# A change to a kernel

A Trainium2 kernel in Tile for eight cores. Each change is traced through the code before it is run; then its result is given, and at the end why.

## The inputs

From the reference program:

~~~python
kernel_name = 'mk_recurrent_d1_jaxref_r8_7c90e2'
~~~

The reference program's inputs, by name, type and shape, before any split over the cores:

~~~text
L0_attn_x: bfloat16 [4, 1024, 256]
L0_attn_q_w: bfloat16 [256, 256]
L0_attn_q_b: bfloat16 [256]
L0_attn_k_w: bfloat16 [256, 256]
L0_attn_k_b: bfloat16 [256]
L0_attn_v_w: bfloat16 [256, 256]
L0_attn_v_b: bfloat16 [256]
L0_attn_o_w: bfloat16 [256, 256]
L0_attn_o_b: bfloat16 [256]
L0_ffn_gate_w: bfloat16 [256, 8]
L0_ffn_fc1_w: bfloat16 [8, 256, 256]
L0_ffn_fc1_b: bfloat16 [8, 256]
L0_ffn_fc2_w: bfloat16 [8, 256, 256]
L0_ffn_fc2_b: bfloat16 [8, 256]
L0_ffn_alpha: bfloat16 [8]
~~~

## The kernel

This version passes the check below.

~~~python
from contextlib import ExitStack
import concourse.bass as bass
from concourse import mybir
F32 = mybir.dt.float32
BF16 = mybir.dt.bfloat16
U32 = mybir.dt.uint32
ACTF = mybir.ActivationFunctionType
ALU = mybir.AluOpType
ENG = mybir.EngineType
SHIFT = 38.0
EPS = 1e-5
def input_shard_spec():
    return {"L0_attn_x": (("core_a", "core_b"), None, None)}
def kernel(tc, ins, outs):
    nc = tc.nc
    out = outs[0]
    x = ins["L0_attn_x"]
    with ExitStack() as st:
        st.enter_context(nc.allow_low_precision(reason="bf16 operands, fp32 accumulation"))
        st.enter_context(nc.allow_non_contiguous_dma(reason="small bias loads"))
        sb = st.enter_context(tc.sbuf_pool(name="sb", bufs=1))
        wk = st.enter_context(tc.sbuf_pool(name="wk", bufs=2))
        lnp = st.enter_context(tc.sbuf_pool(name="lnp", bufs=4))
        pb = st.enter_context(tc.sbuf_pool(name="pb", bufs=5))
        big = st.enter_context(tc.psum_pool(name="big", bufs=3))
        sm = st.enter_context(tc.psum_pool(name="sm", bufs=1))
        dram = st.enter_context(tc.tile_pool(name="dr", bufs=1, space=bass.MemoryType.DRAM))
        st.enter_context(tc.manual_schedule(
            engines={ENG.PE, ENG.Activation, ENG.DVE, ENG.Pool, ENG.SP}))
        xr = x[0].rearrange("(j p) d -> p j d", p=128)
        xa = sb.tile([128, 8, 256], BF16, name="xa")
        wnat = {n: sb.tile([128, 2, 256], BF16, name=f"w{n}n") for n in "qkvo"}
        qraw = sb.tile([1, 4, 4, 16], BF16, name="qraw")
        kraw = sb.tile([1, 4, 4, 16], BF16, name="kraw")
        vcol = sb.tile([128, 2], BF16, name="vcol")
        obraw = sb.tile([1, 256], BF16, name="obraw")
        qA = sb.tile([128, 4, 4, 32], BF16, name="qA")
        kA = sb.tile([128, 4, 4, 32], BF16, name="kA")
        qR = sb.tile([128, 128], BF16, name="qR")
        kR = sb.tile([128, 128], BF16, name="kR")
        gwt = sb.tile([128, 2, 8], BF16, name="gwt")
        f1 = sb.tile([128, 8, 2, 256], BF16, name="f1")
        f2 = sb.tile([128, 8, 2, 256], BF16, name="f2")
        fb1 = sb.tile([128, 8, 2], BF16, name="fb1")
        alp = sb.tile([128, 8], BF16, name="alp")
        def load_x(eng, t):
            js = slice(2 * t, 2 * t + 2)
            eng.dma_start(out=xa[:, js, :], in_=xr[:, js, :])
        def load_w(eng, n):
            eng.dma_start(
                out=wnat[n][:],
                in_=ins[f"L0_attn_{n}_w"][:, :].rearrange("(c p) d -> p c d", p=128),
            )
        def load_f(eng, t_, n, e):
            eng.dma_start(
                out=t_[:, e : e + 4],
                in_=ins[f"L0_ffn_{n}_w"][e : e + 4].rearrange("e (c p) i -> p e c i", p=128),
            )
        epst = sb.tile([128, 1], F32, name="epst")
        nc.vector.memset(epst[:], EPS)
        dum = sb.tile([128, 1], F32, name="dum")
        nc.scalar.activation(out=dum[:], in_=epst[:], func=ACTF.Sqrt, bias=epst[:])
        load_x(nc.sync, 0)
        load_w(nc.sync, "q")
        load_x(nc.sync, 1)
        load_w(nc.sync, "k")
        nc.sync.dma_start(
            out=qraw[:], in_=ins["L0_attn_q_b"][:].rearrange("(o t g d) -> o t g d", o=1, t=4, g=4)
        )
        nc.sync.dma_start(
            out=kraw[:], in_=ins["L0_attn_k_b"][:].rearrange("(o t g d) -> o t g d", o=1, t=4, g=4)
        )
        load_x(nc.sync, 2)
        load_x(nc.sync, 3)
        load_w(nc.sync, "v")
        nc.sync.dma_start(
            out=gwt[:], in_=ins["L0_ffn_gate_w"][:, :].rearrange("(c p) e -> p c e", p=128)
        )
        def iota(ap, pat, base=0, cm=0):
            nc.gpsimd.iota(ap, pat, base=base, channel_multiplier=cm,
                           allow_small_or_imprecise_dtypes=True)
        pidx = sb.tile([128, 1], F32, name="pidx")
        idc = sb.tile([128, 128], F32, name="idc")
        jlo = sb.tile([128, 128], F32, name="jlo")
        irow = sb.tile([33, 128], F32, name="irow")
        thr = sb.tile([128, 1], F32, name="thr")
        par = sb.tile([128, 8], F32, name="par")
        mhalf = sb.tile([128, 4], F32, name="mhalf")
        hsrc = sb.tile([128, 2], F32, name="hsrc")
        wqT = sb.tile([128, 2, 16, 32], BF16, name="wqT")
        wkT = sb.tile([128, 2, 16, 32], BF16, name="wkT")
        VA = sb.tile([128, 8, 16, 32], BF16, name="VA")
        ones = sb.tile([128, 128], BF16, name="ones")
        cmb = sb.tile([128, 4, 32], BF16, name="cmb")
        cT = sb.tile([128, 4, 128], BF16, name="cT")
        fb2 = sb.tile([128, 256], BF16, name="fb2")
        obr = sb.tile([128, 256], BF16, name="obr")
        ident = sb.tile([128, 128], BF16, name="ident")
        hv = sb.tile([128, 1], F32, name="hv")
        perm = sb.tile([128, 128], BF16, name="perm")
        mA = sb.tile([128, 2, 128], BF16, name="mA")
        mB = sb.tile([128, 2, 64], BF16, name="mB")
        iota(pidx[:], [[0, 1]], cm=1)
        iota(idc[:], [[1, 128]])
        iota(jlo[:, 0:64], [[2, 64]])
        iota(jlo[:, 64:128], [[2, 64]], base=1)
        nc.gpsimd.memset(wqT[:], 0.0)
        nc.vector.memset(hsrc[:, 0:1], 0.0)
        nc.vector.memset(hsrc[:, 1:2], 1.0)
        nc.vector.memset(mhalf[:], -0.5)
        warmt = sb.tile([128, 512], BF16, name="warmt")
        nc.vector.memset(warmt[:], 0.0)
        nc.vector.memset(qA[:], 0.0)
        nc.vector.memset(kA[:], 0.0)
        nc.vector.memset(qR[:], 0.0)
        nc.vector.memset(kR[:], 0.0)
        nc.vector.memset(qR[0:1, :], 1.0)
        nc.vector.memset(kR[0:1, :], 1.0)
        nc.vector.memset(qA[0:1, :, :, 0:1], 1.0)
        nc.vector.memset(qA[0:1, :, :, 18:19], 1.0)
        nc.vector.memset(qA[32:33, :, :, 17:18], 1.0)
        nc.vector.memset(kA[0:1, :, :, 17:18], 1.0)
        nc.vector.memset(kA[0:1, :, :, 18:19], -SHIFT)
        nc.vector.memset(kA[32:33, :, :, 0:1], -1.0)
        nc.vector.tensor_scalar(out=ident[:], in0=idc[:], scalar1=pidx[:], scalar2=None,
                                op0=ALU.is_equal)
        iota(irow[:], [[2, 128]])
        nc.gpsimd.memset(wkT[:], 0.0)
        nc.gpsimd.memset(VA[:, :, :, 0:1], 1.0)
        nc.gpsimd.memset(VA[:, :, :, 17:32], 0.0)
        for g in range(4):
            iota(thr[32 * g : 32 * g + 32, :], [[0, 1]], cm=4)
        iota(par[:], [[1, 8]])
        nc.gpsimd.memset(ones[:], 1.0)
        nc.gpsimd.memset(cmb[:], 0.0)
        nc.gpsimd.memset(cT[:], 0.0)
        nc.gpsimd.memset(fb2[:], 0.0)
        nc.gpsimd.memset(obr[:], 0.0)
        every = sb.tile([128, 4, 8, 256], BF16, name="every")
        cc = st.enter_context(
            tc.collective(replica_groups=[list(range(8))], shared_outs=[every[:]], sems=3)
        )
        pid = nc.partition_id()
        h = pid % 2
        xo = sb.tile([128, 4, 256], BF16, name="xo")
        xor = x[0].rearrange("(t p h) d -> h p t d", t=4, p=128, h=2)
        nc.sync.dma_start(out=xo[:], in_=xor[bass.ds(h, 1)][0])
        load_f(nc.sync, f1, "fc1", 0)
        nc.sync.dma_start(out=vcol[:], in_=ins["L0_attn_v_b"][:].rearrange("(c p) -> p c", p=128))
        nc.sync.dma_start(out=obraw[:], in_=ins["L0_attn_o_b"][:].partition_broadcast(1))
        nc.sync.dma_start(
            out=fb1[:], in_=ins["L0_ffn_fc1_b"][:, :].rearrange("e (c p) -> p e c", p=128)
        )
        load_f(nc.sync, f1, "fc1", 4)
        nc.sync.dma_start(out=alp[:], in_=ins["L0_ffn_alpha"][:].partition_broadcast(128))
        load_w(nc.sync, "o")
        nc.sync.dma_start(out=fb2[0:8, :], in_=ins["L0_ffn_fc2_b"][:, :])
        load_f(nc.sync, f2, "fc2", 0)
        load_f(nc.sync, f2, "fc2", 4)
        def c_perm():
            nc.vector.tensor_copy(out=hv[:], in_=hsrc[:, bass.ds(h, 1)])
            nc.vector.tensor_scalar(out=jlo[:, 0:64], in0=jlo[:, 0:64], scalar1=hv[:],
                                    scalar2=None, op0=ALU.add)
            nc.vector.tensor_scalar(out=jlo[:, 64:128], in0=jlo[:, 64:128], scalar1=hv[:],
                                    scalar2=None, op0=ALU.subtract)
            nc.vector.tensor_scalar(out=perm[:], in0=jlo[:], scalar1=pidx[:], scalar2=None,
                                    op0=ALU.is_equal)
        def c_rows():
            nc.vector.tensor_copy(out=qR[32:33, :], in_=jlo[32:33, :])
            nc.vector.tensor_scalar(out=kR[32:33, :], in0=irow[32:33, :], scalar1=hv[32:33, :],
                                    scalar2=None, op0=ALU.add)
            nc.vector.tensor_copy(out=qA[0:1, :, :, 1:17], in_=qraw[:])
            nc.vector.tensor_scalar(out=kA[0:1, :, :, 1:17], in0=kraw[:], scalar1=0.25,
                                    scalar2=None, op0=ALU.mult)
        def mask_consts():
            for b in range(2):
                thb = sb.tile([128, 1], F32, name=f"thb{b}")
                nc.vector.tensor_scalar(out=thb[:], in0=thr[:], scalar1=2.0 * b, scalar2=hv[:],
                                        op0=ALU.add, op1=ALU.add)
                nc.vector.tensor_scalar(out=mB[:, b, :], in0=jlo[:, 0:64], scalar1=thb[:],
                                        scalar2=None, op0=ALU.is_equal)
                nc.vector.tensor_scalar(out=mA[:, b, :], in0=jlo[:], scalar1=thb[:],
                                        scalar2=-1.0e30, op0=ALU.is_gt, op1=ALU.mult)
        CQ = sb.tile([128, 4, 128], F32, name="CQ")
        CK = sb.tile([128, 4, 128], F32, name="CK")
        def cq_ck():
            for A, r, C, tag in ((qA, qR, CQ, "mm"), (kA, kR, CK, "oacc")):
                cp = sm.tile([128, 4, 128], F32, name=tag, tag=tag)
                for T in range(4):
                    nc.tensor.matmul(out=cp[:, T, :], lhsT=A[:, T].rearrange("o g d -> o (g d)"),
                                     rhs=r[:], start=True, stop=True)
                nc.scalar.activation(out=C[:], in_=cp[:], func=ACTF.Copy)
        wvT = sb.tile([128, 2, 256], BF16, name="wvT")
        woT = sb.tile([128, 2, 256], BF16, name="woT")
        def wtrans(n):
            tag = "mm" if n in "qo" else "oacc"
            ps = sm.tile([128, 2, 256], BF16, name=tag, tag=tag)
            for oc in range(2):
                for kc in range(2):
                    nc.tensor.transpose(
                        out=ps[:, kc, oc * 128 : (oc + 1) * 128],
                        in_=wnat[n][:, oc, kc * 128 : (kc + 1) * 128],
                        identity=ident[:],
                    )
            return ps
        def wev(n, ps):
            if n in "qk":
                nc.scalar.activation(
                    out=(wqT if n == "q" else wkT)[:, :, :, 1:17],
                    in_=ps[:].rearrange("p c (h d) -> p c h d", d=16),
                    func=ACTF.Copy, scale=1.0 if n == "q" else 0.25,
                )
            else:
                nc.scalar.activation(out=(wvT if n == "v" else woT)[:], in_=ps[:], func=ACTF.Copy)
        def fold_bias():
            bp = sm.tile([1, 256], F32, name="mm", tag="mm")
            for kc in range(2):
                nc.tensor.matmul(out=bp[:], lhsT=vcol[:, kc : kc + 1], rhs=woT[:, kc, :],
                                 start=kc == 0, stop=kc == 1)
            nc.vector.tensor_tensor(out=obr[0:1, :], in0=bp[:], in1=obraw[:], op=ALU.add)
        xn = sb.tile([128, 8, 256], BF16, name="xn")
        xnT = sb.tile([128, 2, 8, 128], BF16, name="xnT")
        QT = sb.tile([128, 4, 8, 128], BF16, name="QT")
        KT = sb.tile([128, 4, 4, 128], BF16, name="KT")
        lnb = {}
        def ln_stats(t):
            st6 = lnp.tile([128, 2, 6], F32, name="st6")
            mv = lnp.tile([128, 2, 2], F32, name="mv")
            rs = lnp.tile([128, 2], F32, name="rs")
            for i in range(2):
                nc.vector.bn_stats(out=st6[:, i, :], in_=xa[:, 2 * t + i, :])
            for i in range(2):
                nc.vector.bn_aggr(out=mv[:, i, :], in_=st6[:, i, :])
            nc.scalar.activation(out=rs[:], in_=mv[:, :, 1], func=ACTF.Sqrt, bias=epst[:])
            lnb[t] = (mv, rs)
        def ln_apply(t):
            mv, rs = lnb[t]
            nc.vector.reciprocal(out=rs[:], in_=rs[:])
            for i in range(2):
                nc.vector.tensor_scalar(
                    out=xn[:, 2 * t + i, :], in0=xa[:, 2 * t + i, :], scalar1=mv[:, i, 0:1],
                    scalar2=rs[:, i : i + 1], op0=ALU.subtract, op1=ALU.mult,
                )
        def trans(t):
            ps = big.tile([128, 2, 2, 128], F32, name="big", tag="big")
            for kc in range(2):
                for i in range(2):
                    nc.tensor.matmul(
                        out=ps[:, kc, i, :], lhsT=xn[:, 2 * t + i, kc * 128 : (kc + 1) * 128],
                        rhs=perm[:], start=True, stop=True,
                    )
            nc.scalar.activation(out=xnT[:, :, 2 * t : 2 * t + 2, :], in_=ps[:], func=ACTF.Copy)
        qps = {}
        kvs = {}
        def q_mm(t):
            qp = qps[t] = big.tile([128, 4, 256], F32, name="big", tag="big")
            for T in range(4):
                for kc in range(2):
                    nc.tensor.matmul(
                        out=qp[:, T, :], lhsT=wqT[:, kc, 4 * T : 4 * T + 4, :],
                        rhs=xnT[:, kc, 2 * t : 2 * t + 2, :], start=kc == 0, stop=kc == 1,
                    )
        def q_ev(t):
            nc.vector.tensor_tensor(
                out=QT[:, :, 2 * t : 2 * t + 2, :],
                in0=qps[t][:].rearrange("p t (j c) -> p t j c", j=2),
                in1=CQ[:].unsqueeze(2).to_broadcast([128, 4, 2, 128]), op=ALU.add)
        def kv_mm(t):
            kv = kvs[t] = big.tile([128, 2, 512], F32, name="big", tag="big")
            kp = kv[:, 0].rearrange("p (t c) -> p t c", t=4)
            for T in range(4):
                for kc in range(2):
                    nc.tensor.matmul(
                        out=kp[:, T, :], lhsT=wkT[:, kc, 4 * T : 4 * T + 4, :],
                        rhs=xnT[:, kc, 2 * t : 2 * t + 2, 0:64], start=kc == 0, stop=kc == 1,
                    )
            vp = kv[:, 1].rearrange("p (j c) -> p j c", j=2)
            for i in range(2):
                for kc in range(2):
                    nc.tensor.matmul(
                        out=vp[:, i, :], lhsT=xnT[:, kc, 2 * t + i, :], rhs=wvT[:, kc, :],
                        start=kc == 0, stop=kc == 1,
                    )
        def k_ev(t):
            nc.vector.tensor_tensor(
                out=KT[:, :, t, :], in0=kvs[t][:, 0].rearrange("p (t c) -> p t c", t=4),
                in1=CK[:], op=ALU.add)
        def v_ev(t):
            nc.scalar.activation(
                out=VA[:, 2 * t : 2 * t + 2, :, 1:17],
                in_=kvs[t][:, 1].rearrange("p (j h d) -> p j h d", j=2, d=16), func=ACTF.Copy)
        def warm(n):
            wp = big.tile([128, 2, 512], F32, name="big", tag="big")
            for i in range(n):
                nc.tensor.matmul(out=wp[:, 0, :], lhsT=warmt[:, 0:128], rhs=warmt[:],
                                 start=True, stop=True)
        xoT = sb.tile([128, 2, 512], BF16, name="xoT")
        G = sb.tile([128, 8, 512], BF16, name="G")
        fb1f = sb.tile([128, 8, 2], F32, name="fb1f")
        def router_pe():
            ps = big.tile([128, 2, 512], F32, name="big", tag="big")
            for kc in range(2):
                for J in range(8):
                    nc.tensor.matmul(
                        out=ps[:, kc, 64 * J : 64 * J + 64],
                        lhsT=xa[:, J, kc * 128 : (kc + 1) * 128], rhs=perm[:, 0:64],
                        start=True, stop=True)
            nc.scalar.activation(out=xoT[:], in_=ps[:], func=ACTF.Copy)
        def router_lg():
            lgp = sm.tile([128, 5, 8], F32, name="mm", tag="mm")
            for t in range(4):
                for kc in range(2):
                    nc.tensor.matmul(out=lgp[:, t, :], lhsT=xoT[:, kc, 128 * t : 128 * t + 128],
                                     rhs=gwt[:, kc, :], start=kc == 0, stop=kc == 1)
            for kc in range(2):
                nc.tensor.matmul(out=lgp[:, 4, :], lhsT=ones[:], rhs=gwt[:, kc, :],
                                 start=kc == 0, stop=kc == 1)
            return lgp
        def fb1c():
            nc.vector.tensor_copy(out=fb1f[:], in_=fb1[:])
        def router_stats():
            st2 = sb.tile([128, 4, 6], F32, name="st2")
            mv2 = sb.tile([128, 4, 2], F32, name="mv2")
            rs2 = sb.tile([128, 4], F32, name="rs2")
            for t in range(4):
                nc.vector.bn_stats(out=st2[:, t, :], in_=xo[:, t, :])
            for t in range(4):
                nc.vector.bn_aggr(out=mv2[:, t, :], in_=st2[:, t, :])
            nc.vector.tensor_scalar(out=rs2[:], in0=mv2[:, :, 1], scalar1=EPS, scalar2=None,
                                    op0=ALU.add)
            nc.gpsimd.tensor_tensor(out=rs2[:], in0=rs2[:], in1=mhalf[:], op=ALU.pow)
            return mv2, rs2
        def router_dve(lgp, rst):
            mv2, rs2 = rst
            gs = sb.tile([128, 8], F32, name="gs")
            nc.vector.tensor_copy(out=gs[:], in_=lgp[:, 4, :])
            lg = sb.tile([128, 4, 8], F32, name="lg")
            nmg = sb.tile([128, 4, 8], F32, name="nmg")
            bc = [128, 4, 8]
            nc.gpsimd.tensor_tensor(out=nmg[:], in0=gs[:].unsqueeze(1).to_broadcast(bc),
                                    in1=mv2[:, :, 0:1].to_broadcast(bc), op=ALU.mult)
            nc.vector.tensor_tensor(out=lg[:], in0=lgp[:, 0:4, :], in1=nmg[:], op=ALU.subtract)
            return lg, rs2, bc
        def router_dve1(r):
            lg, rs2, bc = r
            nc.vector.tensor_tensor(out=lg[:], in0=lg[:],
                                    in1=rs2[:].unsqueeze(2).to_broadcast(bc), op=ALU.mult)
            mx = sb.tile([128, 4, 8], F32, name="mx")
            mi = sb.tile([128, 4, 8], U32, name="mi")
            for t in range(4):
                nc.vector.max(out=mx[:, t, :], in_=lg[:, t, :])
            for t in range(4):
                nc.vector.max_index(out=mi[:, t, :], in_max=mx[:, t, :], in_values=lg[:, t, :])
            mif = sb.tile([128, 4, 2], F32, name="mif")
            nc.vector.tensor_copy(out=mif[:], in_=mi[:, :, 0:2])
            dl = sb.tile([128, 4], F32, name="dl")
            ex = sb.tile([128, 4], F32, name="ex")
            w12 = sb.tile([128, 4, 2], F32, name="w12")
            nc.gpsimd.tensor_tensor(out=dl[:], in0=mx[:, :, 1], in1=mx[:, :, 0], op=ALU.subtract)
            oh = sb.tile([128, 4, 2, 8], F32, name="oh")
            bc4 = [128, 4, 2, 8]
            nc.vector.tensor_tensor(
                out=oh[:], in0=par[:].unsqueeze(1).unsqueeze(1).to_broadcast(bc4),
                in1=mif[:].unsqueeze(3).to_broadcast(bc4), op=ALU.is_equal)
            return lg, oh, dl, ex, w12, bc, bc4
        def router_exp(r):
            nc.scalar.activation(out=r[3][:], in_=r[2][:], func=ACTF.Tanh, scale=0.5)
        def router_dve2(r):
            lg, oh, dl, ex, w12, bc, bc4 = r
            for k in range(2):
                nc.gpsimd.tensor_scalar(out=w12[:, :, k], in0=ex[:], scalar1=k - 0.5, scalar2=0.5,
                                        op0=ALU.mult, op1=ALU.add)
            nc.gpsimd.tensor_tensor(out=oh[:], in0=oh[:],
                                    in1=w12[:].unsqueeze(3).to_broadcast(bc4), op=ALU.mult)
            nc.gpsimd.tensor_tensor(out=lg[:], in0=oh[:, :, 0, :], in1=oh[:, :, 1, :], op=ALU.add)
            nc.gpsimd.tensor_tensor(out=cmb[:, :, 0:8], in0=lg[:],
                                    in1=alp[:].unsqueeze(1).to_broadcast(bc), op=ALU.mult)
        def router_out():
            cps = sm.tile([32, 4, 128], BF16, name="mm", tag="mm")
            for t in range(4):
                nc.tensor.transpose(out=cps[:, t, :], in_=cmb[:, t, :], identity=ident[:])
            nc.vector.tensor_copy(out=cT[0:32], in_=cps[:])
            cd = dram.tile([8, 512], BF16, name="cd")
            nc.sync.dma_start(out=cd[:], in_=cT[0:8].rearrange("p t c -> p (t c)"))
            for e in range(0, 8, 4):
                nc.sync.dma_start(out=G[:, e : e + 4], in_=cd[e : e + 4, :].partition_broadcast(128))
        hT = sb.tile([128, 8, 2, 512], BF16, name="hT")
        def ffn1(e):
            hp = big.tile([128, 2, 512], F32, name="big", tag="big")
            for ic in range(2):
                for kc in range(2):
                    nc.tensor.matmul(
                        out=hp[:, ic, :], lhsT=f1[:, e, kc, ic * 128 : (ic + 1) * 128],
                        rhs=xnT[:, kc, :, 0:64], start=kc == 0, stop=kc == 1,
                    )
            for ic in range(2):
                nc.scalar.activation(out=hT[:, e, ic, :], in_=hp[:, ic, :], func=ACTF.Gelu,
                                     bias=fb1f[:, e, ic : ic + 1])
        def hmul(e):
            nc.vector.tensor_tensor(
                out=hT[:, e], in0=hT[:, e], in1=G[:, e].unsqueeze(1).to_broadcast([128, 2, 512]),
                op=ALU.mult)
        gt = sb.tile([128, 4, 256], F32, name="gt")
        def ffn2(a):
            box = {}
            def first(i):
                if i == 0:
                    box["fp"] = sm.tile([128, 2, 256], F32, name="mm", tag="mm")
                nc.tensor.matmul(out=box["fp"][:, i, :], lhsT=cT[:, 2 * a + i, :], rhs=fb2[:],
                                 start=i == 0, stop=False, skip_group_check=True)
            def mid(i, e, ic):
                c = 128 * (2 * a + i)
                nc.tensor.matmul(
                    out=box["fp"][:, i, :], lhsT=hT[:, e, ic, c : c + 128], rhs=f2[:, e, ic, :],
                    start=False, stop=e == 7 and ic == 1, skip_group_check=True)
            def last():
                th = wk.tile([128, 2, 256], F32, name="th")
                nc.scalar.activation(out=th[:], in_=box["fp"][:], func=ACTF.Tanh, scale=0.5)
                nc.vector.scalar_tensor_tensor(out=gt[:, 2 * a : 2 * a + 2, :], in0=th[:],
                                               scalar=1.0, in1=box["fp"][:], op0=ALU.add,
                                               op1=ALU.mult)
            l = [lambda i=i: first(i) for i in range(2)]
            for e in range(8):
                for ic in range(2):
                    for i in range(2):
                        l.append(lambda i=i, e=e, ic=ic: mid(i, e, ic))
            l.append(last)
            return l
        oaccs = {}
        Ps = {}
        aTs = {}
        def qk_exp(t, J):
            imm = float(128 * J - 256 * t)
            odd = J == 2 * t + 1
            w = 64 if odd else 128
            lo = 128 - w
            P = pb.tile([128, 4, 4, 128], BF16, name="P")
            Ps[t, J] = P
            for gp in range(2):
                s = big.tile([128, 2, 512], F32, name="big", tag="big")
                for T in range(4):
                    for g2 in range(2):
                        g = 2 * gp + g2
                        nc.tensor.matmul(
                            out=s[:, g2, T * w : T * w + w],
                            lhsT=QT[32 * g : 32 * g + 32, T, J, :],
                            rhs=KT[32 * g : 32 * g + 32, T, t, lo:128],
                            start=T == 0, stop=T == 3 and J < 2 * t,
                            tile_position=(32 * g, 0), skip_group_check=True,
                        )
                if J >= 2 * t:
                    for b in range(2):
                        for g2 in range(2):
                            g = 2 * gp + g2
                            nc.tensor.matmul(
                                out=s[:, g2, 0 : 4 * w].rearrange(
                                    "p (t c) -> p t c", t=4)[:, :, 0:64],
                                lhsT=mA[32 * g : 32 * g + 32, b, :],
                                rhs=mB[32 * g : 32 * g + 32, b, :].unsqueeze(1).to_broadcast(
                                    [32, 4, 64]),
                                start=False, stop=b == 1,
                                tile_position=(32 * g, 0), skip_group_check=True,
                            )
                nc.scalar.activation(
                    out=P[:, 2 * gp : 2 * gp + 2, :, lo:128],
                    in_=s[:, :, 0 : 4 * w].rearrange("p g (t c) -> p g t c", t=4),
                    func=ACTF.Exp, bias=imm)
        def pv(t, J):
            if J == 0:
                oaccs[t] = sm.tile([128, 4, 128], F32, name="oacc", tag="oacc")
            P = Ps.pop((t, J))
            lo = 64 if J == 2 * t + 1 else 0
            for T in range(4):
                for g in range(4):
                    nc.tensor.matmul(
                        out=oaccs[t][32 * g : 32 * g + 32, T, lo:128],
                        lhsT=VA[:, J, 4 * T + g, :], rhs=P[:, g, T, lo:128],
                        start=J == 0 and T == 0, stop=J == 2 * t + 1,
                        tile_position=(0, 32 * g), skip_group_check=True)
        def ev_o(t):
            os_ = wk.tile([128, 4, 128], BF16, name="os")
            nc.vector.tensor_copy(out=os_[:], in_=oaccs[t][:])
            return os_
        def norm(os_):
            tp = sm.tile([128, 4, 4, 32], BF16, name="oacc", tag="oacc")
            for T in range(4):
                nc.tensor.transpose(out=tp[:, T].rearrange("p g d -> p (g d)"), in_=os_[:, T, :],
                                    identity=ident[:])
            rc = wk.tile([128, 4, 4, 1], F32, name="rc")
            nc.vector.reciprocal(out=rc[:], in_=tp[:, :, :, 0:1])
            at = wk.tile([128, 16, 16], BF16, name="at")
            nc.vector.tensor_tensor(out=at[:].rearrange("p (t g) d -> p t g d", t=4),
                                    in0=tp[:, :, :, 1:17],
                                    in1=rc[:].to_broadcast([128, 4, 4, 16]), op=ALU.mult)
            return at
        def trans_o(t, at):
            aps = sm.tile([128, 2, 128], BF16, name="oacc", tag="oacc")
            atf = at[:].rearrange("p h d -> p (h d)")
            for kc in range(2):
                nc.tensor.transpose(out=aps[:, kc, :], in_=atf[:, kc * 128 : (kc + 1) * 128],
                                    identity=ident[:])
            aTs[t] = sb.tile([128, 2, 128], BF16, name=f"aT{t}")
            nc.vector.tensor_copy(out=aTs[t][:], in_=aps[:])
        def final(t, n, k):
            sp = sm.tile([128, n, 256], F32, name="mm", tag="mm")
            for i in range(n):
                nc.tensor.matmul(out=sp[:, i, :], lhsT=ones[:], rhs=obr[:], start=i == 0,
                                 stop=False, skip_group_check=True)
                for kc in range(2):
                    nc.tensor.matmul(out=sp[:, i, :], lhsT=aTs[t + i][:, kc, :], rhs=woT[:, kc, :],
                                     start=False, stop=kc == 1, skip_group_check=True)
            ts = slice(t, t + n)
            v = wk.tile([128, n, 256], F32, name="v")
            nc.vector.scalar_tensor_tensor(out=v[:], in0=gt[:, ts, :], scalar=0.5, in1=sp[:],
                                           op0=ALU.mult, op1=ALU.mult)
            ot = sb.tile([128, n, 256], BF16, name=f"ot{t}")
            nc.vector.tensor_tensor(out=ot[:], in0=v[:], in1=xo[:, ts, :], op=ALU.add)
            ev = every[:, ts] if n == 1 else every[:, ts].rearrange("p t r d -> p r t d")
            src = ot[:, 0, :] if n == 1 else ot[:]
            inc = 0
            for i in range(n):
                inc += cc.remote_dma_broadcast_einops(
                    every[:, t + i], ot[:, i, :], remote_sem=cc.sems[k],
                    repeat="R p f -> S p R f")
            cc.wait_inc(cc.sems[k], inc, acquire=[every[:, ts]])
            orr = out[:, :, :].rearrange("b (t p h) d -> t p b (h d)", t=4, p=128, h=2)
            for i in range(n):
                nc.sync.dma_start(
                    out=orr[t + i], in_=every[:, t + i].rearrange("p (b h) d -> p b (h d)", h=2))
        warm(5)
        c_perm()
        pq = wtrans("q")
        wev("q", pq)
        ln_stats(0)
        pk = wtrans("k")
        ln_stats(1)
        ln_apply(0)
        c_rows()
        warm(3)
        trans(0)
        wev("k", pk)
        ln_stats(2)
        ln_apply(1)
        warm(4)
        cq_ck()
        q_mm(0)
        trans(1)
        pv_ = wtrans("v")
        ln_apply(2)
        ln_stats(3)
        wev("v", pv_)
        q_ev(0)
        kv_mm(0)
        q_mm(1)
        k_ev(0)
        ln_apply(3)
        trans(2)
        v_ev(0)
        q_ev(1)
        kv_mm(1)
        k_ev(1)
        trans(3)
        v_ev(1)
        q_mm(2)
        router_pe()
        q_ev(2)
        fb1c()
        ffn1(0)
        kv_mm(2)
        v_ev(2)
        k_ev(2)
        ffn1(1)
        q_mm(3)
        q_ev(3)
        ffn1(2)
        kv_mm(3)
        v_ev(3)
        k_ev(3)
        mask_consts()
        rst = router_stats()
        ffn1(3)
        po = wtrans("o")
        wev("o", po)
        ffn1(4)
        lgp = router_lg()
        rr = router_dve(lgp, rst)
        rr = router_dve1(rr)
        ffn1(5)
        ffn1(6)
        router_exp(rr)
        router_dve2(rr)
        fold_bias()
        ffn1(7)
        units = [(t, J) for t in range(4) for J in range(2 * t + 2)]
        fa, fb = ffn2(0), ffn2(1)
        def fill(l, n):
            for _ in range(min(n, len(l))):
                l.pop(0)()
        pend = []
        stage = {}
        for k, (t, J) in enumerate(units):
            qk_exp(t, J)
            pend.append((t, J))
            if k == 1:
                router_out()
            if k == 5:
                for e in range(8):
                    hmul(e)
            fill(fa if 6 <= k < 11 else fb if 13 <= k < 18 else [], 7)
            if stage:
                tt = stage["t"]
                if stage["n"] == 1:
                    stage["at"] = norm(stage["os"])
                    stage["n"] = 2
                    continue
                trans_o(tt, stage["at"])
                stage = {}
            for _ in range(2):
                if len(pend) > 1:
                    u = pend.pop(0)
                    pv(*u)
                    if u[1] == 2 * u[0] + 1:
                        stage = {"t": u[0], "n": 1, "os": ev_o(u[0])}
                        break
            if k == 12:
                final(0, 2, 0)
            if k == 19:
                final(2, 1, 1)
        pv(*pend.pop(0))
        os_ = ev_o(3)
        at = norm(os_)
        trans_o(3, at)
        final(3, 1, 2)
~~~

## The check

Each version is built for the chip and then run in the instruction-level simulator with its race detector on. The run must end, and the outputs must be finite and agree with the reference within bounds. A version can fail by a data race, a semaphore race, a deadlock, NaN or inf, wrong values, a read of memory that it has not written, or a refusal by the build. The simulator fills memory that was never written with NaN and refuses most reads of bytes that still belong to an earlier tile. Tile gives a tile its slot at its first write; tiles of one tag take their slots in the order in which the code first writes them, while other ready work may be reordered; a deadlock over slots is found when the kernel is built.

## Change 1, to the kernel above

~~~diff
--- before.py
+++ after.py
@@ -7,7 +7,10 @@
 ACTF = mybir.ActivationFunctionType
 ALU = mybir.AluOpType
 ENG = mybir.EngineType
-SHIFT = 38.0
+AX = mybir.AxisListType
+SHIFT = 25.0
+HI = 75.0
+LO = 68.0
 EPS = 1e-5
 def input_shard_spec():
     return {"L0_attn_x": (("core_a", "core_b"), None, None)}
@@ -181,6 +184,127 @@
                                         scalar2=None, op0=ALU.is_equal)
                 nc.vector.tensor_scalar(out=mA[:, b, :], in0=jlo[:], scalar1=thb[:],
                                         scalar2=-1.0e30, op0=ALU.is_gt, op1=ALU.mult)
+        sel = sb.tile([128, 2, 4, 16], BF16, name="sel")
+        inv = sb.tile([16, 4, 4, 2], F32, name="inv")
+        lov = sb.tile([16, 4], F32, name="lov")
+        mN = sb.tile([128, 2, 128], BF16, name="mN")
+        mpad = sb.tile([128, 4, 4, 32], BF16, name="mpad")
+        gm = sb.tile([16, 4, 4], F32, name="gm")
+        gsqs = {}
+        def guard_memsets():
+            nc.gpsimd.memset(sel[:], 0.0)
+            for g in range(4):
+                for T in range(4):
+                    c = 4 * T + g
+                    nc.gpsimd.memset(sel[32 * g : 32 * g + 32, 0, T, c : c + 1], 1.0)
+            nc.gpsimd.memset(inv[:], 0.0)
+            for t in range(1, 4):
+                for J in range(2 * t + 2):
+                    if (t, J) != (1, 1):
+                        lim = HI + SHIFT + max(0, 256 * t - 128 * J - 127)
+                        nc.gpsimd.memset(inv[:, t, J // 2, J % 2 : J % 2 + 1], 1.0 / (lim * lim))
+            nc.gpsimd.memset(lov[:, 0:1], 0.0)
+            nc.gpsimd.memset(lov[:, 1:4], 1.0 / (LO - SHIFT))
+            nc.gpsimd.memset(mpad[:], 0.0)
+        def guard_consts():
+            d1 = sb.tile([128, 2], F32, name="gd1")
+            tok = sb.tile([128, 2], F32, name="tok")
+            nc.vector.tensor_scalar(out=d1[:, 0:1], in0=thr[:], scalar1=4.0, scalar2=None,
+                                    op0=ALU.is_ge)
+            nc.vector.tensor_scalar(out=d1[:, 1:2], in0=thr[:], scalar1=64.0, scalar2=d1[:, 0:1],
+                                    op0=ALU.is_le, op1=ALU.mult)
+            nc.vector.tensor_scalar(out=sel[:, 0], in0=sel[:, 0], scalar1=d1[:, 1:2], scalar2=None,
+                                    op0=ALU.mult)
+            nc.vector.tensor_scalar(out=sel[:, 1], in0=sel[:, 0], scalar1=-1.0, scalar2=None,
+                                    op0=ALU.mult)
+            nc.vector.tensor_scalar(out=tok[:, 0:1], in0=pidx[:], scalar1=2.0, scalar2=hv[:],
+                                    op0=ALU.mult, op1=ALU.add)
+            nc.vector.tensor_scalar(out=tok[:, 1:2], in0=tok[:, 0:1], scalar1=-128.0, scalar2=None,
+                                    op0=ALU.add)
+            for b in range(2):
+                nc.vector.tensor_scalar(out=mN[:, b, :], in0=jlo[:], scalar1=tok[:, b : b + 1],
+                                        scalar2=-1.0e30, op0=ALU.is_gt, op1=ALU.mult)
+        def guard_sq(t):
+            gsq = gsqs[t] = wk.tile([128, 4, 512], BF16, name="gsq")
+            js = slice(2 * t, 2 * t + 2)
+            q = QT[:, :, js, :].rearrange("p t j c -> p t (j c)")
+            nc.gpsimd.tensor_tensor(out=gsq[:, :, 0:256], in0=q, in1=q, op=ALU.mult)
+            nc.gpsimd.tensor_tensor(out=gsq[:, :, 256:384], in0=KT[t][:], in1=KT[t][:],
+                                    op=ALU.mult)
+            for j in range(2):
+                nc.gpsimd.tensor_tensor(
+                    out=gsq[:, :, 384 + 64 * j : 448 + 64 * j], in0=QT[:, :, 2 * t + j, 0:64],
+                    in1=KT[t][:, :, 64 * j : 64 * j + 64], op=ALU.mult)
+        def guard_pe(t):
+            gp = sm.tile([16, 4, 128], F32, name="mm", tag="mm")
+            for T in range(4):
+                for s_, a, b in ((0, 0, 3), (1, 3, 4)):
+                    nc.tensor.matmul(
+                        out=gp[:, a:b, :], lhsT=sel[:, s_, T, :],
+                        rhs=gsqs[t][:, T, 128 * a : 128 * b], start=T == 0 and s_ == 0,
+                        stop=T == 3, skip_group_check=True)
+            nc.vector.tensor_reduce(out=gm[:, t, :], in_=gp[:], axis=AX.X, op=ALU.max)
+        def flag_out(name, terms):
+            fp = sm.tile([1, 1], F32, name="mm", tag="mm")
+            for i, (v, n) in enumerate(terms):
+                nc.tensor.matmul(out=fp[:], lhsT=v[:], rhs=ones[0:n, 0:1], start=i == 0,
+                                 stop=i == len(terms) - 1)
+            f = sb.tile([1, 1], U32, name=name)
+            nc.vector.tensor_scalar(out=f[:], in0=fp[:], scalar1=1.0, scalar2=None, op0=ALU.min)
+            return f
+        def guard_flag():
+            cs = sb.tile([16, 36], F32, name="cs")
+            c4 = cs[:, 0:32].rearrange("p (t c j) -> p t c j", t=4, c=4)
+            bc = [16, 4, 4, 2]
+            nc.vector.tensor_tensor(
+                out=c4, in0=gm[:, :, 2:3].unsqueeze(3).to_broadcast(bc),
+                in1=gm[:, :, 0:2].unsqueeze(1).to_broadcast(bc), op=ALU.mult)
+            nc.vector.tensor_tensor(out=c4, in0=c4, in1=inv[:], op=ALU.mult)
+            nc.vector.tensor_tensor(out=cs[:, 32:36], in0=gm[:, :, 3], in1=lov[:], op=ALU.mult)
+            cm = sb.tile([16, 1], F32, name="cm")
+            nc.vector.tensor_reduce(out=cm[:], in_=cs[:], axis=AX.X, op=ALU.max)
+            v16 = sb.tile([16, 1], BF16, name="v16")
+            nc.vector.tensor_scalar(out=v16[:], in0=cm[:], scalar1=1.0, scalar2=None,
+                                    op0=ALU.is_gt)
+            return flag_out("flgA", [(v16, 16)])
+        def max_piece(t, J, g, mx):
+            s_ = sm.tile([128, 4, 128], F32, name="mm", tag="mm")
+            for T in range(4):
+                nc.tensor.matmul(
+                    out=s_[:, T, :], lhsT=KT[t][32 * g : 32 * g + 32, T, :],
+                    rhs=QT[32 * g : 32 * g + 32, T, J, :], start=T == 0,
+                    stop=T == 3 and J < 2 * t, tile_position=(32 * g, 0), skip_group_check=True)
+            if J >= 2 * t:
+                nc.tensor.matmul(
+                    out=s_[:], lhsT=ident[:],
+                    rhs=mN[:, J - 2 * t, :].unsqueeze(1).to_broadcast([128, 4, 128]),
+                    start=False, stop=True, skip_group_check=True)
+            nc.vector.tensor_reduce(out=mx[:, J, g, :], in_=s_[:], axis=AX.X, op=ALU.max)
+        def max_apply(t, mx):
+            m = mx[:, 0]
+            if t:
+                nc.vector.tensor_scalar(out=m, in0=m, scalar1=-256.0 * t, scalar2=None, op0=ALU.add)
+            for J in range(1, 2 * t + 2):
+                nc.vector.scalar_tensor_tensor(out=m, in0=mx[:, J], scalar=128.0 * J - 256.0 * t,
+                                               in1=m, op0=ALU.add, op1=ALU.max)
+            nc.vector.tensor_scalar(out=mpad[:, :, :, 18].rearrange("p t g -> p g t"), in0=m,
+                                    scalar1=-1.0, scalar2=None, op0=ALU.mult)
+            kp = sm.tile([128, 4, 128], F32, name="mm", tag="mm")
+            for T in range(4):
+                nc.tensor.matmul(out=kp[:, T, :], lhsT=mpad[:, T].rearrange("p g d -> p (g d)"),
+                                 rhs=ident[:], start=True, stop=True)
+            nc.vector.tensor_tensor(out=KT[t][:], in0=KT[t][:], in1=kp[:], op=ALU.add)
+        def true_max(t, tag):
+            mx = sb.tile([128, 2 * t + 2, 4, 4], F32, name=f"mx{tag}{t}")
+            for J in range(2 * t + 2):
+                for g in range(4):
+                    max_piece(t, J, g, mx)
+            max_apply(t, mx)
+        def if_flag(f, tiles, tag):
+            rv = nc.values_load(f[0:1, 0:1], engines=[ENG.PE, ENG.DVE], min_val=0, max_val=1)
+            with tc.If(rv == 1):
+                for t in tiles:
+                    true_max(t, tag)
         CQ = sb.tile([128, 4, 128], F32, name="CQ")
         CK = sb.tile([128, 4, 128], F32, name="CK")
         def cq_ck():
@@ -221,7 +345,7 @@
         xn = sb.tile([128, 8, 256], BF16, name="xn")
         xnT = sb.tile([128, 2, 8, 128], BF16, name="xnT")
         QT = sb.tile([128, 4, 8, 128], BF16, name="QT")
-        KT = sb.tile([128, 4, 4, 128], BF16, name="KT")
+        KT = [sb.tile([128, 4, 128], BF16, name=f"KT{t}") for t in range(4)]
         lnb = {}
         def ln_stats(t):
             st6 = lnp.tile([128, 2, 6], F32, name="st6")
@@ -283,7 +407,7 @@
                     )
         def k_ev(t):
             nc.vector.tensor_tensor(
-                out=KT[:, :, t, :], in0=kvs[t][:, 0].rearrange("p (t c) -> p t c", t=4),
+                out=KT[t][:], in0=kvs[t][:, 0].rearrange("p (t c) -> p t c", t=4),
                 in1=CK[:], op=ALU.add)
         def v_ev(t):
             nc.scalar.activation(
@@ -444,7 +568,7 @@
                         nc.tensor.matmul(
                             out=s[:, g2, T * w : T * w + w],
                             lhsT=QT[32 * g : 32 * g + 32, T, J, :],
-                            rhs=KT[32 * g : 32 * g + 32, T, t, lo:128],
+                            rhs=KT[t][32 * g : 32 * g + 32, T, lo:128],
                             start=T == 0, stop=T == 3 and J < 2 * t,
                             tile_position=(32 * g, 0), skip_group_check=True,
                         )
@@ -527,6 +651,7 @@
             for i in range(n):
                 nc.sync.dma_start(
                     out=orr[t + i], in_=every[:, t + i].rearrange("p (b h) d -> p b (h d)", h=2))
+        guard_memsets()
         warm(5)
         c_perm()
         pq = wtrans("q")
@@ -556,9 +681,11 @@
         ln_apply(3)
         trans(2)
         v_ev(0)
+        guard_sq(0)
         q_ev(1)
         kv_mm(1)
         k_ev(1)
+        guard_sq(1)
         trans(3)
         v_ev(1)
         q_mm(2)
@@ -569,15 +696,20 @@
         kv_mm(2)
         v_ev(2)
         k_ev(2)
+        guard_consts()
+        guard_sq(2)
         ffn1(1)
         q_mm(3)
         q_ev(3)
+        guard_pe(0)
         ffn1(2)
         kv_mm(3)
         v_ev(3)
         k_ev(3)
         mask_consts()
         rst = router_stats()
+        guard_sq(3)
+        guard_pe(1)
         ffn1(3)
         po = wtrans("o")
         wev("o", po)
@@ -586,48 +718,79 @@
         rr = router_dve(lgp, rst)
         rr = router_dve1(rr)
         ffn1(5)
+        guard_pe(2)
         ffn1(6)
         router_exp(rr)
         router_dve2(rr)
         fold_bias()
+        guard_pe(3)
         ffn1(7)
-        units = [(t, J) for t in range(4) for J in range(2 * t + 2)]
-        fa, fb = ffn2(0), ffn2(1)
+        fA = guard_flag()
+        if_flag(fA, (1, 2, 3), "a")
+        units = [(t, J) for t in (2, 3, 1, 0) for J in range(2 * t + 2)]
+        fa, fb = ffn2(1), ffn2(0)
+        mx0 = sb.tile([128, 2, 4, 4], F32, name="mx0")
+        mx11 = sb.tile([128, 2, 4, 4], F32, name="mx11")
+        pieces = [(1, 1, g, mx11) for g in range(4)] + [
+            (0, J, g, mx0) for J in range(2) for g in range(4)]
         def fill(l, n):
             for _ in range(min(n, len(l))):
                 l.pop(0)()
+        def piece(n):
+            for _ in range(min(n, len(pieces))):
+                max_piece(*pieces.pop(0))
         pend = []
         stage = {}
         for k, (t, J) in enumerate(units):
+            if k == 12:
+                if_flag(fB, (1,), "b")
             qk_exp(t, J)
             pend.append((t, J))
             if k == 1:
                 router_out()
-            if k == 5:
+            if 1 <= k < 6:
+                piece(1)
+            if k == 6:
+                max_apply(0, mx0)
+                m11 = sb.tile([128, 1], F32, name="m11")
+                nc.vector.tensor_reduce(out=m11[:], in_=mx11[:, 1], axis=AX.XY, op=ALU.max)
+                v128 = sb.tile([128, 1], BF16, name="v128")
+                nc.vector.tensor_scalar(out=v128[:], in0=m11[:], scalar1=HI + 128.0, scalar2=None,
+                                        op0=ALU.is_gt)
+                fB = flag_out("flgB", [(v128, 128)])
+            if k == 6:
                 for e in range(8):
                     hmul(e)
-            fill(fa if 6 <= k < 11 else fb if 13 <= k < 18 else [], 7)
+            fill(fa if 7 <= k < 12 else fb if 12 <= k < 17 else [], 7)
+            done = False
             if stage:
                 tt = stage["t"]
                 if stage["n"] == 1:
                     stage["at"] = norm(stage["os"])
                     stage["n"] = 2
-                    continue
-                trans_o(tt, stage["at"])
-                stage = {}
-            for _ in range(2):
-                if len(pend) > 1:
-                    u = pend.pop(0)
-                    pv(*u)
-                    if u[1] == 2 * u[0] + 1:
-                        stage = {"t": u[0], "n": 1, "os": ev_o(u[0])}
-                        break
-            if k == 12:
-                final(0, 2, 0)
-            if k == 19:
-                final(2, 1, 1)
-        pv(*pend.pop(0))
-        os_ = ev_o(3)
+                    done = True
+                else:
+                    trans_o(tt, stage["at"])
+                    stage = {}
+            if not done:
+                for i in range(2):
+                    if len(pend) > 1:
+                        u = pend.pop(0)
+                        pv(*u)
+                        if i == 0 and 1 <= k < 6:
+                            piece(1)
+                        if u[1] == 2 * u[0] + 1:
+                            stage = {"t": u[0], "n": 1, "os": ev_o(u[0])}
+                            break
+            if 1 <= k < 6:
+                piece(1)
+            if k == 17:
+                final(2, 2, 0)
+        trans_o(1, stage["at"])
+        while pend:
+            pv(*pend.pop(0))
+        os_ = ev_o(0)
+        final(1, 1, 1)
         at = norm(os_)
-        trans_o(3, at)
-        final(3, 1, 2)
+        trans_o(0, at)
+        final(0, 1, 2)
~~~

### Trace

1. Hunks in order.
 - Constants: `SHIFT = 25.0`, `HI`, `LO`, `AX`.
 - New SBUF tiles `sel`, `inv`, `lov`, `mN`, `mpad`, `gm`, and the guard functions. PSUM tag "mm" serves `guard_pe`, `flag_out`, `max_piece` and `max_apply`; tag "gsq" sits in `wk` (bufs=2).
 - `KT` becomes four tiles; `k_ev` and `qk_exp` follow.
 - Guard calls are spread through the prologue, with a `tc.If` before the loop.
 - The loop runs tiles in order 2, 3, 1, 0, with pieces at k=1..5, `max_apply` at 6, a second If at 12, moved fills and finals.

2. `KT[t]` has shape [128, 4, 128]. `k_ev` writes it whole; `qk_exp` slices `[32g.., T, lo:128]`. No use of the old four-dimensional index remains in the hunks or the printed kernel.

3. `guard_memsets` runs on Pool. `sel[32g:32g+32, 0, T, c]` gets ones at c=4T+g. `guard_consts` multiplies by `d1`: `thr` is 4 times the row within a group, so 4..64 keeps rows 1..16, the head dimensions. `sel[:, 1]` is the negative. `hv`, `pidx` and `jlo` are written by `c_perm` and the iotas, earlier in the text.

4. `guard_sq(t)` reads QT tiles 2t and 2t+1 and `KT[t]`. Each call follows both `q_ev(t)` and `k_ev(t)`. Columns: 0:256 squares of QT, 256:384 squares of KT, 384:512 products. Those use `QT[..., 0:64]`, where `jlo[:, 0:64]` is 2j+h, the owned tokens that KT holds; the pairing is right.

5. Can "gsq" with two slots deadlock? `guard_sq(2)` stands before `guard_pe(0)`, the last reader of tile 0. So Pool waits on PE. PE goes through `ffn1(1)`, `q_mm(3)`, `guard_pe(0)`. That last one needs `sel` (DVE, `guard_consts`, placed earlier), gsq 0 (Pool, earlier) and the "mm" slot, whose earlier holder `CQ` was evacuated by ScalarE. None needs Pool past `guard_sq(2)`. `guard_sq(3)` waits on `guard_pe(1)`, which needs "mm" from DVE's reduce 0. On DVE that reduce precedes `router_stats`, whose Pool `pow` sits behind gsq 2, itself freed by `guard_pe(0)`. The graph has no cycle.

6. Written bits in `guard_pe`: T=0, s_=0 starts and writes columns 0:384, clearing the bank's bits on that quadrant. T=0, s_=1 has start False on columns 384:512, where bits are clear, so it overwrites. T=1..3 accumulate. The Trainium skill's PSUM page gives this idiom as valid for disjoint columns. `gm[:, t, :]` gets [16, 4].

7. `guard_flag`: `gm[:, :, 2:3].unsqueeze(3)` is [16,4,1,1] and `gm[:, :, 0:2].unsqueeze(1)` is [16,1,4,2]; both broadcast to [16,4,4,2]. `cs` is filled 0:32 and 32:36 before its reduce. `flag_out` multiplies [16,1] by `ones[0:16, 0:1]`, and a min with 1 gives 0 or 1 in U32. One PSUM input, on VectorE: legal.

8. `max_piece`: four matmuls on row tile 32g fill one bank; T=0 starts. For J>=2t an `ident` matmul over all 128 rows adds `mN` into the same bank. Could this be a row-tile collision? The skill warns of different row tiles of one tiling mode writing one bank at once. Here the second write uses every row group, including group g, so it is not a separate tile that can run beside the first; matmuls complete in program order. The skill does not treat a full-array write after a row-tile write, so some doubt stays. Between two pieces of different g, the single "mm" slot forces a wait on the reduce.

9. Mask sign: `mN[p, b, j]` is -1e30 where jlo > 2p+h-128b; out partition p is a KT token. That is the causal rule for J=2t+b. All values stay finite.

10. `max_apply`: offsets 128J-256t match `imm` in `qk_exp`. For t=0 the loop covers J=1 only. `mpad[..., 18]` receives -m; its product with `ident` lands on row 32g+18, where KT holds -SHIFT and QT holds 1. The shift is common to all keys of a query, so bf16 rounding cancels. Other `mpad` bytes are zeros from Pool.

11. Exponent range without a flag: at most 75 above and -68 for the self score; both fit bf16 and fp32. Tile (1,1) is left out of `inv`, but `mx11 > HI + 128.0` tests it with imm=-128. t=0 always gets its true max. If flag A fires, (1,1) scores are already at most 0, so the second test stays quiet.

12. Pieces: 12 in the list. k=1..5 offer three each (`pv` runs at i=0 each time), so all are issued by k=4. `mx0` and `mx11[:, 1]` are complete before k=6.

13. Loop, by hand. k=1..5: one `pv` each of tile 2. k=6: pv(2,5), stage 2. k=7: norm. k=8: `trans_o(2)`, pv(3,0), pv(3,1). k=9..13: one each up to (3,6). k=14: pv(3,7). k=15: norm. k=16: `trans_o(3)`, pv(1,0), pv(1,1). k=17: pv(1,2), then `final(2, 2, 0)` with aTs 2 and 3 present. k=18: pv(1,3). k=19: norm of 1. After: `trans_o(1)`, pv(0,0), pv(0,1). "oacc" users never interleave.

14. "mm": ffn2 has 35 entries. `fa` takes k=7..11, `fb` k=12..16, each five times seven. The second If comes before `fb` at k=12 and after `fa`'s `last`. `router_out`, pieces, `max_apply` and `flag_out` end by k=6. Does `final(2, 2, 0)` find `gt[2:4]`? `fa` is ffn2(1), so yes; `fb` fills `gt[0:2]` before `final(1, 1, 1)`.

15. The Ifs: `values_load` names PE and DVE, and the body uses just these. `fB` is bound at k=6 and read at 12; `qk_exp` reads KT[1] from k=14. PE waits on DVE's flag, whose inputs are earlier on both queues. How waits balance across a skipped body is not in the printed lines; Tile generates these semaphores.

16. Space: "gsq" adds 8 KiB, the rest about 4 KiB; small. PSUM stays at 6+2 banks.

17. Weighing: no certain fault. Riskiest are the full-array `ident` accumulation after a row tile and the conditional body. The riskiest new access otherwise is gsq 2 over gsq 0, closed by `guard_pe(0)` having no dependence on later Pool work. Forecast: a pass is likelier than not, with a PSUM race as the main alternative.

Verdict before the run: it passes the check (chance of passing: 70 in 100).

### Result

The version passed the check.

## Why change 1 passed

A near version deadlocked:

~~~text
concourse.bass_interp.DeadlockException: Deadlock detected!
Tile mm_1984 (needed by I-1982, BassTileConditionalBlock from kernel.py::305) is waiting for a slot of tag 'mm' (without tag= or offset=, a tile's tag is its name) of pool 'sm' (bufs=1); all of that tag's slots are held by mm_1895.
If the tiles on a line above must be live at the same time, raise bufs= for their tag or give some of them another tag.
Core 0, ins I-2101, InstMatmult from kernel.py::568 deadlocked waiting for instruction I-2098, InstTensorTensor from kernel.py::296 to complete in instruction I-2101
[cut]
~~~

From that version to this one:

~~~diff
--- before.py
+++ after.py
@@ -743,5 +743,5 @@
         stage = {}
         for k, (t, J) in enumerate(units):
-            if k == 14:
+            if k == 12:
                 if_flag(fB, (1,), "b")
             qk_exp(t, J)
~~~

The riskiest spot is the second conditional. `if_flag(fB, (1,), "b")` needs tag "mm" for `max_piece` and `max_apply`, and pool `sm` has one slot per tag. Each `ffn2` list also holds that slot from `first(0)` until `last` reads `box["fp"]`. A list has 2 + 32 + 1 = 35 entries, popped seven per trip: `fa` spans k=7..11, `fb` k=12..16. With `if k == 12:` ahead of `fill`, the block falls exactly between `fa`'s `last` and `fb`'s `first`, so the slot is free.

At k=14 `fb` has popped 14 entries, and its `last` is due at k=16, after the block. The message says `mm_1984`, needed by the conditional block, waits while `mm_1895` holds the only slot. The holder is likely `fb`'s `fp`. The waiting matmul I-2101 is likely `qk_exp` reading `KT[1]`, and I-2098 likely the add that ends `max_apply`. Later work on the queue, `fb`'s remainder included, stays behind that block.

The deciding rule comes from the code and the message: with `bufs=1` and tiles of a tag first written in code order, a tile waits until its predecessor's last reader. k=12 is still early enough, since tile 1's first unit is k=14. The build found the deadlock, so nothing reached a chip.

The trace in hindsight. The forecast was right. Step 14 decided it: it counted 35 entries, put `fa` at k=7..11 and `fb` at k=12..16, and placed the second If between them. 

Step 17 put the `ident` accumulation and the conditional body first and "gsq 2 over gsq 0" after them; the near version broke at a conditional body, but over the "mm" slot that step 14 had closed, which step 17 does not name.

Step 15 left the waits across a skipped body to unprinted lines; the result settles that only for the branch outcomes the run took. Which arms ran is not shown. Step 8's doubt, a full-array `ident` write after a row-tile write in one bank, passed the simulator, but on the chip it is not run.

To carry over. Under `manual_schedule`, when a conditional block whose body needs a single-slot PSUM tag is inserted into a loop that pops a list holding that tag across several trips, count the entries per trip and check that the block falls after one list's last reader and before the next list's first write.
